# A change to a kernel

A Trainium2 kernel in raw Bass. Each change is traced through the code before it is run; then its result is given, and at the end why.

## The inputs

From the reference program:

~~~python
kernel_name = 'mk_decoder_postln_d1_seqx_r8_27a9ef'
~~~

The reference program's inputs, by name, type and shape:

~~~text
x: float32 [32, 128, 128]
ctx_1024: float32 [32, 128, 128]
L0_attn_W_in: float32 [512, 128]
L0_attn_conv_w: float32 [256, 1, 4]
L0_attn_conv_b: float32 [256]
L0_attn_W_x: float32 [96, 256]
L0_attn_W_dt: float32 [256, 64]
L0_attn_b_dt: float32 [256]
L0_attn_A_log: float32 [256, 16]
L0_attn_D_skip: float32 [256]
L0_attn_W_out: float32 [128, 256]
L0_xattn_W_Q: float32 [128, 128]
L0_xattn_W_K: float32 [128, 128]
L0_xattn_W_V: float32 [128, 128]
L0_xattn_W_O: float32 [128, 128]
L0_ffn_w_red: float32 [128, 16]
L0_ffn_wg: float32 [8, 16]
L0_ffn_w1: float32 [8, 128, 512]
L0_ffn_b1: float32 [8, 512]
L0_ffn_w2: float32 [8, 512, 128]
L0_ffn_b2: float32 [8, 128]
~~~

## The kernel

This version passes the check below. Parts that the changes do not touch are left out, as marked.

~~~python
from contextlib import ExitStack
import numpy as np
import concourse.bass as bass
from concourse import mybir
ALU = mybir.AluOpType
ACT = mybir.ActivationFunctionType
AX = mybir.AxisListType
F32 = mybir.dt.float32
BF16 = mybir.dt.bfloat16
I32 = mybir.dt.int32
U32 = mybir.dt.uint32
P = 128
NSEQ = 32
UB = 4
UN = NSEQ // UB
UT = UB * P
H, DH = 8, 16
HV = H // 2
EI, NST, RANK = 256, 16, 64
NE, FF = 8, 512
FC = FF // P
TOK = NSEQ * P
CAP = 2 * TOK
WROW = FF + FC
ROW = P + 2
NT = TOK // P + NE - 1
GT = 3
NG = NT // GT
QR = P // UB
EPS = 1e-5
def at_least(eng, sem, n):
    if isinstance(n, int) and n <= 0:
        return
    eng.wait_ge(sem, n)
class Chain:
    def __init__(self, eng, sem):
        self.eng, self.sem, self.done, self.n = eng, sem, 0, 0
    def __call__(self, ins):
        self.n += 1
        ins.then_inc(self.sem, 1)
        self.eng.wait_ge(self.sem, self.done + self.n)
    def enter(self, rounds, per_round):
        self.before, self.per_round = self.done + self.n, per_round
        self.done, self.n = self.before + rounds * per_round, 0
    def leave(self, rounds):
        assert self.n == self.per_round, f"a round has {self.n} steps"
        self.done, self.n = self.before + rounds * self.per_round, 0
def decoder_program(nc, x_t, x_tok, ctx_t, wz_t, wx_t, wdt_t, small, a_log, wout_t, wqkvo_t,
                    wred_t, wg, w1b, w2, b2, consts, out):
    ctx = ExitStack()
    with ctx:
        def sb(name, shape, dt=F32):
            return ctx.enter_context(nc.sbuf_tensor(name, shape, dt))
        def sem(name):
            return ctx.enter_context(nc.semaphore(name))
        lists = nc.dram_tensor("expert_lists", [(NE + 1) * CAP, ROW], F32, kind="Internal").ap()
        bias_parts = nc.dram_tensor("bias_parts", [3, NE * P], BF16, kind="Internal").ap()
        ps = ctx.enter_context(nc.psum_tensor("ps", [P, 8, 512], F32))
# ... lines 59 to 64 left out
        CW = 2 * P + HV + 32 + 4 + UN + 39 * 8 + 4
# ... lines 66 to 71 left out
        ids = cst[:, o:o + UB]; o += UB
        base = cst[:, o:o + UN]; o += UN
        tnum = cst[0:1, o:o + NT * NE]; o += NT * NE
        ones_c = cst[:, o:o + 1]; o += 4
# ... lines 76 to 91 left out
        VW = H * (2 * DH + DH)
# ... lines 93 to 104 left out
        BW = NE
        bf = sb("bf", [P, 3, BW]); bp = sb("bp", [P, 3, BW], BF16)
        bias = sb("bias", [P, NE * P], BF16)
        NX = 2 * GT
        xr = sb("xr", [P, NX, ROW]); w1t = sb("w1t", [P, NX, WROW]); xrT = sb("xrT", [P, GT, P])
        hp = sb("hp", [P, GT, FF]); hT = sb("hT", [P, GT, FF])
        rsd = sb("rsd", [P, NX, P]); ot = sb("ot", [P, NX, P])
        tix = sb("tix", [P, NX], U32)
        tnew = sb("tnew", [P, NX], U32)
        st3 = sb("st3", [P, NX, 6]); mv3 = sb("mv3", [P, 4, NX])
        ve3 = sb("ve3", [P, NX]); rs3 = sb("rs3", [P, NX]); nb3 = sb("nb3", [P, NX])
        S = {n: sem(n) for n in (
            "consts_in weights_in experts_in bias_in bias_out bias_back memset_done ones_done mix_rows mix_rows_copied "
            "delta_pre delta_raw exp_a exp_b ln_c dax yd_ready router_norm router_pow wg_turned wgT_ready "
            "router_mm "
            "z_ready z_copied z_scaled gate_ready g_ready mixed ln1_var ln1_rstd ln1_shift x1_ready x1_kept x1T_ready "
            "x1T_copied q_ready qbd_ready k_ready k_copied v_ready v_copied "
            "scores shifted exp_ready summed recip_ready attn_ready ctx_ready ctx_copied "
            "proj ln2_sum ln2_var ln2_rstd ln2_shift x2_ready x2T_ready x2T_copied logits diff_ready "
            "gate_exp onehot pos_ready idx_ready pads_out pad_ready counts table_ready "
            "dve act pool rowT rowT_copied hidden biased gelu y_ready res_ready var3 rstd3 "
            "shift3 out_ready ids_kept").split()}
        xt_in = [sem(f"xt_in{p}") for p in range(2)]
        xk_in = [sem(f"xk_in{p}") for p in range(2)]
        ct_in_s = [sem(f"ctx_in{p}") for p in range(2)]
        rows_out = [sem(f"rows_out{k}") for k in range(2 * UB)]
        rows_in = [sem(f"rows_in{k}") for k in range(NX)]
        w1_in = [sem(f"w1_in{k}") for k in range(NX)]
        final_out = [sem(f"final_out{k}") for k in range(NX)]
        def schedule(unit):
            for a in range(-2, UN + 2):
                unit(a)
        def mixer_out(u):
            return ps[:, 2, :] if u == 0 else W0
        def real(u):
            return 0 <= u < UN
        def schedule2(eng, group, chain=None, per_round=0):
            for n in range(5):
                group(n, n // 2, n % 2)
            with eng.Fori(2, NG // 2 - 1) as k:
                if chain:
                    chain.enter(k - 2, per_round)
                group(2 * k + 1, k, 1)
                group(2 * k + 2, k + 1, 0)
                if chain:
                    chain.leave(NG // 2 - 3)
            for n in range(NG - 2, NG + 2):
                group(n, n // 2, n % 2)
        block = ctx.enter_context(nc.Block())
        @block.sync
        def _(sp):
            def load(n):
                par, cols = n % 2, bass.ds(n * UT, UT)
                at_least(sp, S["z_ready"], 2 * (n - 1))
                sp.dma_start(xt[:, par, :], x_t[:, cols]).then_inc(xt_in[par], 16)
                at_least(sp, S["ln1_var"], n - 1)
                sp.dma_start(xk[:, par, :], x_tok[:, cols]).then_inc(xk_in[par], 16)
                at_least(sp, S["v_ready"], n - 1)
                sp.dma_start(ct_in[:, par, :], ctx_t[:, cols]).then_inc(ct_in_s[par], 16)
            sp.dma_start(wx[:, :, :], wx_t).then_inc(S["consts_in"], 16)
            sp.dma_start(wdt[:, :], wdt_t).then_inc(S["consts_in"], 16)
            sp.dma_start(sm[:, :], small).then_inc(S["consts_in"], 16)
            sp.dma_start(alog[:, :, :], a_log).then_inc(S["consts_in"], 16)
            sp.dma_start(cst[:, :], consts).then_inc(S["consts_in"], 16)
            sp.dma_start(wz[:, :], wz_t).then_inc(S["weights_in"], 16)
            load(0)
            sp.dma_start(wout[:, :, :], wout_t).then_inc(S["weights_in"], 16)
            sp.dma_start(wqkvo[:, :, :], wqkvo_t).then_inc(S["weights_in"], 16)
            sp.dma_start(wred[:, :], wred_t).then_inc(S["weights_in"], 16)
            sp.dma_start(wgs[:, :], wg).then_inc(S["weights_in"], 16)
            load(1)
            sp.dma_start(bf[:, 0, :], b2).then_inc(S["bias_in"], 16)
            sp.dma_start(w2s[:, :], w2).then_inc(S["experts_in"], 16)
            sp.wait_ge(S["bias_out"], 1)
            sp.dma_start(bias_parts.rearrange("k (p f) -> p k f", p=P), bp[:, :, :]).then_inc(S["bias_back"], 16)
            sp.wait_ge(S["bias_back"], 16)
            sp.wait_ge(S["memset_done"], 4)
            sp.dma_start(bias[0:3, :], bias_parts).then_inc(S["bias_back"], 16)
            for n in range(2, UN):
                load(n)
            sp.wait_ge(S["pad_ready"], 1)
            sp.wait_ge(S["counts"], 2)
            for e in range(NE // 2):
                at = sp.value_load(pad_at[0:1, e:e + 1], min_val=0, max_val=NE * CAP)
                sp.dma_start(lists[bass.ds(at, P), :], pad[:, :]).then_inc(S["pads_out"], 16)
            sp.wait_ge(S["table_ready"], 1)
            first = sp.value_load(tab[0:1, 0, 0:1], min_val=0, max_val=NE * CAP)
            for n, q in enumerate(rows_out):
                sp.wait_ge(q, 16 * (UN // 2 + n // UB))
            sp.wait_ge(S["pads_out"], 16 * NE)
            def group(n, k, par):
                if isinstance(n, int) and n >= NG:
                    return
                for s in range(GT):
                    t = n * GT + s
                    slot = par * GT + s
                    if not (isinstance(n, int) and n < 2):
                        at_least(sp, S["res_ready"], t - NX + 1)
                    if isinstance(t, int) and t == 0:
                        at = first
                    else:
                        at = sp.value_load(tab[0:1, 0, bass.ds(t, 1)], min_val=0, max_val=NE * CAP)
                    sp.dma_start(xr[:, slot, :], lists[bass.ds(at, P), :]).then_inc(rows_in[slot], 16)
                    row = at // CAP * P
                    sp.dma_start(w1t[:, slot, :], w1b[bass.ds(row, P), :]).then_inc(w1_in[slot], 16)
            group(0, 0, 0)
            group(1, 0, 1)
            with sp.Fori(1, (NG + 1) // 2 - 1) as k:
                group(2 * k, k, 0)
                group(2 * k + 1, k, 1)
            group(NG - 1, NG // 2, 0)
        @block.tensor
        def _(pe):
            mm, tr = nc.tensor.matmul, nc.tensor.transpose
            pe.wait_ge(S["consts_in"], 80)
            pe.wait_ge(S["ones_done"], 1)
            for c in range(2):
                mm(W0[:, 0:96], ones_f[:, :], wx[:, c, :], start=(c == 0), stop=(c == 1))
            for c in range(2):
                last = mm(W1[0:RANK, 0:1], wx[:, c, 0:RANK], ones_f[:, 0:1], start=(c == 0), stop=(c == 1))
            last.then_inc(S["mix_rows"], 1)
            pe.wait_ge(S["mix_rows_copied"], 1)
            for c in range(2):
                last = mm(W2[:, c:c + 1], wdt[:, c * P:(c + 1) * P], dlt[:, :], start=True, stop=True)
            last.then_inc(S["delta_raw"], 1)
            def router():
                pe.wait_ge(S["router_norm"], 2)
                pe.wait_ge(S["weights_in"], 80)
                tr(CT[0:16, 0:NE], g8[:, 0:16], ident[0:NE, 0:NE]).then_inc(S["wg_turned"], 1)
                pe.wait_ge(S["wgT_ready"], 1)
                mm(CT[:, 16:16 + NE], wred[:, :], wgT[:, :], start=True, stop=True).then_inc(S["router_mm"], 1)
            def front(u):
                if real(u):
                    par = u % 2
                    at_least(pe, S["ln1_var"], u)
                    at_least(pe, S["x2T_copied"], u - 3)
                    mm(W0, wz[:, 0:P], xt[:, par, :], start=True, stop=True).then_inc(S["z_ready"], 1)
            def back(u):
                if real(u):
                    par = u % 2
                    pe.wait_ge(xt_in[par], (u // 2 + 1) * 16)
                    if u == 0:
                        pe.wait_ge(S["weights_in"], 80)
                    at_least(pe, S["z_copied"], 2 * u)
                    at_least(pe, S["v_copied"], u - 1)
                    mm(W1, wz[:, P:2 * P], xt[:, par, :], start=True, stop=True).then_inc(S["z_ready"], 1)
            def mix(u):
                if real(u):
                    pe.wait_ge(S["g_ready"], u + 1)
                    for b in range(UB):
                        for c in range(2):
                            last = mm(mixer_out(u)[:, b * P:(b + 1) * P], g[:, c, b * P:(b + 1) * P], wout[:, c, :],
                                      start=(c == 0), stop=(c == 1))
                    last.then_inc(S["mixed"], 1)
            def turn_x1(u):
                if real(u):
                    pe.wait_ge(S["x1_ready"], u + 1)
                    pe.wait_ge(S["z_copied"], 2 * min(u + 2, UN))
                    for b in range(UB):
                        last = tr(W1[:, b * P:(b + 1) * P], x1[:, b, :], ident)
                    last.then_inc(S["x1T_ready"], 1)
            def keys(u):
                if real(u):
                    pe.wait_ge(S["x1T_copied"], u + 1)
                    pe.wait_ge(ct_in_s[u % 2], (u // 2 + 1) * 16)
                    mm(W1, wqkvo[:, 1, :], ct_in[:, u % 2, :], start=True, stop=True).then_inc(S["k_ready"], 1)
            def queries(u):
                if real(u):
                    pe.wait_ge(S["x1T_copied"], u + 1)
                    at_least(pe, S["ln2_sum"], u - 1)
                    if u == 0:
                        pe.wait_ge(S["router_mm"], 1)
                    mm(W2, wqkvo[:, 0, :], x1T[:, :], start=True, stop=True).then_inc(S["q_ready"], 1)
            def values(u):
                if real(u):
                    pe.wait_ge(S["k_copied"], u + 1)
                    for b in range(UB):
                        last = mm(W1[:, b * P:(b + 1) * P], ct_in[:, u % 2, b * P:(b + 1) * P],
                                  wqkvo[:, 2, :], start=True, stop=True)
                    last.then_inc(S["v_ready"], 1)
            def score(u, j):
                if real(u):
                    i = UB * u + j
                    if j == 0:
                        pe.wait_ge(S["qbd_ready"], u + 1)
                        pe.wait_ge(S["k_copied"], u + 1)
                    if i == 1:
                        pe.wait_ge(S["ln1_var"], 1)
                    at_least(pe, S["recip_ready"], i - 1)
                    for hh in range(2):
                        half = slice(hh * P // 2, (hh + 1) * P // 2)
                        last = mm(ps[:, 2 * (j % 2) + hh, :], kt[half, j, :], qbd[half, u % 2, :, j, :],
                                  start=True, stop=True)
                    last.then_inc(S["scores"], 1)
            def head_sum(u, j):
                if real(u):
                    pe.wait_ge(S["exp_ready"], UB * u + j + 1)
                    for h in range(H):
                        last = mm(ps[:, 2 * (j % 2), 0:P], ident, E[:, j, h, :], start=(h == 0), stop=(h == H - 1))
                    last.then_inc(S["summed"], 1)
            def context(u, j):
                if real(u):
                    pe.wait_ge(S["attn_ready"], UB * u + j + 1)
                    if j == 0:
                        pe.wait_ge(S["v_copied"], u + 1)
                        at_least(pe, S["ctx_copied"], u)
                    for odd in range(2):
# ... lines 312 to 317 left out
            def project(u):
                if real(u):
                    pe.wait_ge(S["ctx_copied"], u + 1)
                    at_least(pe, S["diff_ready"], u)
                    pe.wait_ge(S["qbd_ready"], min(u + 2, UN))
                    for b in range(UB):
                        last = mm(W2[:, b * P:(b + 1) * P], ctT[:, b, :], wqkvo[:, 3, :],
                                  start=True, stop=True)
                    last.then_inc(S["proj"], 1)
            def turn_x2(u):
                if real(u):
                    pe.wait_ge(S["x2_ready"], u + 1)
                    pe.wait_ge(S["ln1_var"], min(u + 4, UN))
                    for t in range(UB):
                        last = tr(W0[:, t * P:(t + 1) * P], x2[:, u % 2, t, 0:P], ident)
                    last.then_inc(S["x2T_ready"], 1)
            def route_logits(u):
                if real(u):
                    pe.wait_ge(S["x2T_copied"], u + 1)
                    pe.wait_ge(S["qbd_ready"], min(u + 3, UN))
                    pe.wait_ge(S["ln2_sum"], u + 1)
                    for t in range(UB):
                        last = mm(W2[:, t * NE:(t + 1) * NE], x2T[:, t, :], wr[:, :], start=True, stop=True)
                    last.then_inc(S["logits"], 1)
            def positions(u):
                if real(u):
                    pe.wait_ge(S["onehot"], u + 1)
                    pe.wait_ge(S["shifted"], min(UB * (u + 2) + 2, UB * UN))
                    kw = dict(skip_group_check=True)
                    pos = ps[:, 3, 0:UB * NE]
# ... lines 348 to 380 left out
            schedule(unit)
            pe.wait_ge(S["idx_ready"], UN)
            mm(W0[:, 0:NE], ones_b[:, :], seen[:, 1, :], start=True, stop=True).then_inc(S["counts"], 1)
            XT = ps[:, 0, 0:P]
            pe.wait_ge(S["table_ready"], 1)
            pe.wait_ge(S["experts_in"], 16)
            pe.wait_ge(S["bias_back"], 32)
            def turn_rows(t, k, slot):
                pe.wait_ge(rows_in[slot], 16 * (k + 1))
                at_least(pe, S["rowT_copied"], t)
                tr(XT, xr[:, slot, 0:P], ident).then_inc(S["rowT"], 1)
            turn_rows(0, 0, 0)
            def group(n, k, par):
                whole = isinstance(n, int)
                for s in range(GT):
                    t = n * GT + s
                    if not whole or t < NT:
                        slot = par * GT + s
                        pe.wait_ge(w1_in[slot], 16 * (k + 1))
                        if not whole or t >= GT:
                            at_least(pe, S["biased"], t - GT + 1)
                        pe.wait_ge(S["rowT_copied"], t + 1)
                        for c in range(FC):
                            last = mm(ps[:, 1 + s, c * P:(c + 1) * P], w1t[:, slot, c * P:(c + 1) * P],
                                      xrT[:, s, :], start=True, stop=True)
                        last.then_inc(S["hidden"], 1)
                    if not whole or t + 1 < NT:
                        if s < 2:
                            turn_rows(t + 1, k, par * GT + s + 1)
                        else:
                            turn_rows(t + 1, k if par == 0 else k + 1, (1 - par) * GT)
                    if not whole or (2 <= t < NT + 2):
                        sc = (s - 2) % GT
                        e = pe.value_load(tab[0:1, 1, bass.ds(t - 2, 1)], min_val=0, max_val=NE - 1)
                        Y = ps[:, 4 + (par * GT + s) % 2, 0:P]
                        if not whole or t > 3:
                            at_least(pe, S["res_ready"], t - 3)
                        mm(Y, ones3[:, :], bias[:, bass.ds(e * P, P)], start=True, stop=False)
                        pe.wait_ge(S["gelu"], t - 1)
                        for c in range(FC):
                            last = mm(Y, hT[:, sc, c * P:(c + 1) * P], w2s[:, bass.ds(e * FF + c * P, P)],
                                      start=False, stop=(c == FC - 1))
                        last.then_inc(S["y_ready"], 1)
            schedule2(pe, group)
        @block.scalar
        def _(act):
            A = nc.scalar.activation
# ... lines 428 to 436 left out
            def exps(u, j):
                if real(u):
                    act.wait_ge(S["shifted"], UB * u + j + 1)
                    A(E[:, j, :, :], E[:, j, :, :], ACT.Exp).then_inc(S["exp_ready"], 1)
            def z_copy(u):
                if real(u):
                    act.wait_ge(S["z_ready"], 2 * u + 2)
                    at_least(act, S["g_ready"], u)
                    if u < 2:
                        A(sg[:, :, :], ps[:, 4:6, :], ACT.Tanh, scale=0.5).then_inc(S["gate_ready"], 1)
                    else:
                        A(zs[:, :, :], ps[:, 4:6, :], ACT.Identity).then_inc(S["z_copied"], 1)
            def z_tanh(u):
                if real(u) and u >= 2:
                    A(sg[:, :, :], ps[:, 4:6, :], ACT.Tanh, scale=0.5).then_inc(S["z_copied"], 1)
            def gate(u):
                if real(u) and u >= 2:
                    act.wait_ge(S["z_copied"], 2 * u + 2)
                    A(sg[:, :, :], sg[:, :, :], ACT.Identity, bias=ones_c).then_inc(S["gate_ready"], 1)
            def normed_x1(u):
                if real(u):
                    act.wait_ge(S["ln1_shift"], u + 1)
                    at_least(act, S["x1T_ready"], u)
                    at_least(act, S["x1_kept"], u)
                    for b in range(UB):
                        last = A(x1[:, b, :], xs[:, b, :], ACT.Identity, bias=nb[:, b:b + 1], scale=rs[:, b:b + 1])
                    last.then_inc(S["x1_ready"], 1)
            def copy_x1T(u):
                if real(u):
                    act.wait_ge(S["x1T_ready"], u + 1)
                    at_least(act, S["q_ready"], u)
                    A(x1T[:, :], W1, ACT.Identity).then_inc(S["x1T_copied"], 1)
            def head_queries(u):
                if real(u):
                    act.wait_ge(S["q_ready"], u + 1)
                    at_least(act, S["scores"], UB * (u - 1))
                    for v_ in range(HV):
                        last = A(qbd[:, u % 2, v_, :, :], W2, ACT.Identity, scale=hmask[:, v_:v_ + 1])
                    last.then_inc(S["qbd_ready"], 1)
            def copy_keys(u):
                if real(u):
                    act.wait_ge(S["k_ready"], u + 1)
                    at_least(act, S["scores"], UB * u)
                    A(kt[:, :, :], W1, ACT.Identity).then_inc(S["k_copied"], 1)
            def copy_values(u):
                if real(u):
                    act.wait_ge(S["v_ready"], u + 1)
                    at_least(act, S["ctx_ready"], UB * (u - 1))
                    if u < 2:
                        act.wait_ge(S["memset_done"], 5)
                    A(vbd[:, u % 2, :, :].rearrange("p b (h w) -> p b h w", w=3 * DH)[:, :, :, 0:DH],
                      W1, ACT.Identity).then_inc(S["v_copied"], 1)
            def copy_context(u):
                if real(u):
                    act.wait_ge(S["ctx_ready"], UB * (u + 1))
                    at_least(act, S["proj"], u)
                    A(ctT[:, :, :], CT, ACT.Identity).then_inc(S["ctx_copied"], 1)
            def normed_x2(u):
                if real(u):
                    act.wait_ge(S["ln2_shift"], u + 1)
                    if u >= 2:
                        for t in range(UB):
                            act.wait_ge(rows_out[u % 2 * UB + t], 16 * ((u + 1) // 2))
                    A(x2[:, u % 2, :, P + 1], ids, ACT.Identity, bias=base[:, u:u + 1])
                    for b in range(UB):
                        last = A(x2[:, u % 2, b, 0:P], xs2[:, b, :], ACT.Identity, bias=nb2[:, b:b + 1],
                                 scale=rs2[:, b:b + 1])
                    last.then_inc(S["x2_ready"], 1)
            def copy_x2T(u):
                if real(u):
                    act.wait_ge(S["x2T_ready"], u + 1)
                    at_least(act, S["logits"], u)
                    A(x2T[:, :, :], W0, ACT.Identity).then_inc(S["x2T_copied"], 1)
            def route_exp(u):
                if real(u):
                    act.wait_ge(S["diff_ready"], u + 1)
                    A(er[:, :, :], df[:, :, :], ACT.Exp).then_inc(S["gate_exp"], 1)
# ... lines 514 to 532 left out
            for e in range(NE // 2, NE):
                at = act.value_load(pad_at[0:1, e:e + 1], min_val=0, max_val=NE * CAP)
                act.dma_start(lists[bass.ds(at, P), :], pad[:, :]).then_inc(S["pads_out"], 16)
            def copy_rows(t, n, s, slot):
                act.wait_ge(S["rowT"], t + 1)
                if not isinstance(t, int) or t >= GT:
                    at_least(act, S["hidden"], t - GT + 1)
                if not isinstance(t, int) or t >= NX:
                    at_least(act, S["ids_kept"], n - 1)
                A(tnew[:, slot:slot + 1], xr[:, slot, P + 1:ROW], ACT.Identity)
                A(xrT[:, s, :], ps[:, 0, 0:P], ACT.Identity).then_inc(S["rowT_copied"], 1)
            copy_rows(0, 0, 0, 0)
            def group(n, k, par):
                whole = isinstance(n, int)
                for s in range(GT):
                    t = n * GT + s
                    if not whole or t + 1 < NT:
                        copy_rows(t + 1, n + (s + 1) // GT, (s + 1) % GT, (par * GT + s + 1) % NX)
                    if not whole or t < NT:
                        act.wait_ge(S["biased"], t + 1)
                        if not whole or t >= GT:
                            at_least(act, S["y_ready"], t - GT + 1)
                        A(hT[:, s, :], hp[:, s, :], ACT.Gelu).then_inc(S["gelu"], 1)
                    if s < 2 and (not whole or 2 <= n):
                        act.wait_ge(S["shift3"], n - 1)
                        for slot in range(par * GT + s, par * GT + 2 * s + 1):
                            if not whole or n >= 4:
                                act.wait_ge(final_out[slot], 16 * (k - 1))
                            A(ot[:, slot, :], rsd[:, slot, :], ACT.Identity, bias=nb3[:, slot:slot + 1],
                              scale=rs3[:, slot:slot + 1]).then_inc(S["out_ready"], 1)
            schedule2(act, group)
        @block.vector
        def _(dve):
            V = nc.vector
# ... lines 567 to 639 left out
            def variance(st, mv, ve, done):
                V.tensor_tensor(mv[:, 1], st[:, :, 1], st[:, :, 4], ALU.subtract)
                link(V.scalar_tensor_tensor(mv[:, 2], st[:, :, 2], P * EPS, st[:, :, 5], ALU.add, ALU.add))
                V.scalar_tensor_tensor(mv[:, 0], mv[:, 1], 0.5, st[:, :, 1], ALU.mult, ALU.subtract)
                link(V.scalar_tensor_tensor(mv[:, 3], mv[:, 1], 0.25, mv[:, 1], ALU.mult, ALU.mult))
                V.scalar_tensor_tensor(ve, mv[:, 2], 1.0 / P, mv[:, 3], ALU.mult, ALU.add).then_inc(done, 1)
            def layer_norm(xs, st, mv, ve, done):
                for b in range(UB):
                    last = V.bn_stats(st[:, b, :], xs[:, b, :])
                link(last)
                variance(st, mv, ve[:, :], done)
            lg = W2[:, 0:UB * NE].rearrange("p (t e) -> p t e", t=UB)
            pos = ps[:, 3, 0:UB * NE].rearrange("p (t e) -> p t e", t=UB)
            def maximum(u, j):
                if real(u):
                    dve.wait_ge(S["scores"], UB * u + j + 1)
                    pp = 2 * (j % 2)
                    link(V.tensor_reduce(mx[:, j % 2, :], ps[:, pp:pp + 2, :].rearrange("p g (h q) -> p q (g h)", h=4),
                                         AX.X, ALU.max))
            def shift(u, j):
                if real(u):
                    pp = 2 * (j % 2)
                    at_least(dve, S["ctx_ready"], UB * u + j - 3)
                    V.tensor_tensor(E[:, j, :, :], ps[:, pp:pp + 2, :].rearrange("p g (h q) -> p (g h) q", h=4),
                                    mx[:, j % 2, :].unsqueeze(1).to_broadcast([P, H, P]),
                                    ALU.subtract).then_inc(S["shifted"], 1)
            def inverse(u, j):
                if real(u):
                    i = UB * u + j
                    dve.wait_ge(S["summed"], i + 1)
                    at_least(dve, S["attn_ready"], i - 1)
                    V.reciprocal(re[:, j % 2, :], ps[:, 2 * (j % 2), 0:P]).then_inc(S["recip_ready"], 1)
            def last_weights():
                jj = UB - 1
                dve.wait_ge(S["recip_ready"], UB * UN)
                V.tensor_tensor(E[:, jj, :, :], E[:, jj, :, :],
                                re[:, jj % 2, :].unsqueeze(1).to_broadcast([P, H, P]), ALU.mult)
                dve.wait_ge(S["attn_ready"], UB * UN - 1)
                V.tensor_copy(mx[0:1, 0, 0:1], re[0:1, jj % 2, 0:1]).then_inc(S["attn_ready"], 1)
            def early_gate(u):
                dve.wait_ge(S["gate_ready"], u + 1)
                V.scalar_tensor_tensor(zs[:, :, :], sg[:, :, :], 1.0, ps[:, 4:6, :], ALU.add,
                                       ALU.mult).then_inc(S["z_copied"], 2)
            def ln1(u):
                if real(u):
                    dve.wait_ge(S["mixed"], u + 1)
                    dve.wait_ge(xk_in[u % 2], 16 * (u // 2 + 1))
                    at_least(dve, S["x1_ready"], u)
                    link(V.tensor_tensor(xs[:, :, :], mixer_out(u).rearrange("p (b d) -> p b d", b=UB),
                                         xk[:, u % 2, :].rearrange("p (b d) -> p b d", b=UB), ALU.add))
                    layer_norm(xs, st, mv, ve, S["ln1_var"])
            def keep_x1(u):
                if real(u):
                    dve.wait_ge(S["x1_ready"], u + 1)
                    V.tensor_copy(x1r[:, u % 2, :, :], x1[:, :, :]).then_inc(S["x1_kept"], 1)
            def ln2(u):
                if real(u):
                    dve.wait_ge(S["proj"], u + 1)
                    at_least(dve, S["x2_ready"], u)
                    dve.wait_ge(S["x1_kept"], u + 1)
                    V.tensor_tensor(xs2[:, :, :], W2.rearrange("p (b d) -> p b d", b=UB),
                                    x1r[:, u % 2, :, :], ALU.add).then_inc(S["ln2_sum"], 1)
                    dve.wait_ge(S["ln2_sum"], u + 1)
                    layer_norm(xs2, st2, mv2, ve2, S["ln2_var"])
            def best_logit(u):
                if real(u):
                    dve.wait_ge(S["logits"], u + 1)
                    link(V.tensor_reduce(r4[:, 0, :], lg, AX.X, ALU.max))
                    V.tensor_tensor(df[:, :, :], lg, r4[:, 0, :].unsqueeze(2).to_broadcast([P, UB, NE]),
                                    ALU.subtract).then_inc(S["diff_ready"], 1)
            def choose(u):
                if real(u):
                    dve.wait_ge(S["diff_ready"], u + 1)
                    link(V.scalar_tensor_tensor(rk[:, :, :].rearrange("p t e -> p (t e)"),
                                                df[:, :, :].rearrange("p t e -> p (t e)"), 0.0, rank,
                                                ALU.is_ge, ALU.mult))
                    link(V.tensor_reduce(r4[:, 1, :], rk[:, :, :], AX.X, ALU.max))
                    link(V.tensor_tensor(oh[:, :, :], rank.rearrange("p (t e) -> p t e", t=UB),
                                         r4[:, 1, :].unsqueeze(2).to_broadcast([P, UB, NE]), ALU.is_equal))
                    V.tensor_reduce(cu[:, :], oh[:, :, :].rearrange("p t e -> p e t"), AX.X,
                                    ALU.add).then_inc(S["onehot"], 1)
            def own_positions(u):
                if real(u):
                    dve.wait_ge(S["pos_ready"], u + 1)
                    link(V.tensor_tensor(pr[:, :, :], pos, oh[:, :, :], ALU.mult))
            def places(u):
                if real(u):
                    par = u % 2
                    dve.wait_ge(S["onehot"], u + 1)
                    V.tensor_tensor(seen[:, par, :], seen[:, 1 - par, :], cu[:, :], ALU.add)
                    link(V.tensor_reduce(r4[:, 2, :], pr[:, :, :], AX.X, ALU.add))
                    link(V.scalar_tensor_tensor(r4[:, 3, :], r4[:, 1, :], float(-CAP), r4[:, 2, :],
                                                ALU.mult, ALU.add))
                    dve.wait_ge(S["gate_exp"], u + 1)
                    link(V.tensor_reduce(r4[:, 4, :], er[:, :, :], AX.X, ALU.add))
                    V.reciprocal(x2[:, par, :, P], r4[:, 4, :])
                    V.tensor_scalar(idx[:, par, :], r4[:, 3, :], float(NE * CAP), None,
                                    ALU.add).then_inc(S["idx_ready"], 1)
            def unit(a):
                if a < 0:
                    early_gate(a + 2)
                if a == -2:
                    router()
                maximum(a, 0)
                shift(a, 0)
                best_logit(a - 2)
                maximum(a, 1)
                choose(a - 2)
                shift(a, 1)
                keep_x1(a)
                inverse(a, 0)
                own_positions(a - 2)
                ln2(a - 1)
                inverse(a, 1)
                maximum(a, 2)
                shift(a, 2)
                maximum(a, 3)
                shift(a, 3)
                ln1(a + 2)
                inverse(a, 2)
                places(a - 2)
                inverse(a, 3)
                if a == UN - 1:
                    last_weights()
            schedule(unit)
            dve.wait_ge(S["counts"], 1)
            link(V.tensor_copy(cn[:, 0, :], W0[:, 0:NE]))
            link(V.tensor_scalar(cn[0:1, 1, :], rank[0:1, 0:NE], float(-CAP), float(NE * CAP), ALU.mult, ALU.add))
            V.tensor_tensor(pad_at[:, :], cn[0:1, 1, :], cn[0:1, 0, :], ALU.add).then_inc(S["counts"], 1)
            link(V.tensor_scalar(cn[0:1, 3, :], cn[0:1, 0, :], float(P - 1), 1.0 / P, ALU.add, ALU.mult))
            link(V.tensor_scalar(cni[:, :], cn[0:1, 3, :], 1.0 / 256 - 0.5, None, ALU.add))
            link(V.tensor_copy(cn[0:1, 4, :], cni[:, :]))
            link(V.tensor_tensor_scan(cn[0:1, 5, :], cn[0:1, 4, :], cn[0:1, 4, :], 0.0, ALU.add, ALU.bypass))
            g3 = ge[:, :, :].rearrange("p k (t e) -> p k t e", e=NE)
            link(V.tensor_tensor(g3[:, 0], tnum.rearrange("p (t e) -> p t e", e=NE),
                                 cn[0:1, 5, :].unsqueeze(1).to_broadcast([1, NT, NE]), ALU.is_ge))
            link(V.tensor_reduce(tb[:, 0, :], g3[:, 0], AX.X, ALU.add))
            link(V.tensor_tensor(g3[:, 1], g3[:, 0],
                                 cn[0:1, 4, :].unsqueeze(1).to_broadcast([1, NT, NE]), ALU.mult))
            link(V.tensor_reduce(tb[:, 1, :], g3[:, 1], AX.X, ALU.add))
            link(V.tensor_tensor(tb[:, 2, :], tnum.rearrange("p (t e) -> p t e", e=NE)[:, :, 0], tb[:, 1, :], ALU.subtract))
            link(V.tensor_scalar(tb[:, 3, :], tb[:, 0, :], float(CAP), None, ALU.mult))
            link(V.scalar_tensor_tensor(tb[:, 4, :], tb[:, 2, :], float(P), tb[:, 3, :], ALU.mult, ALU.add))
            link(V.tensor_scalar(tab[:, 0, :], tb[:, 4, :], float(NE * CAP), None, ALU.min))
            V.tensor_scalar(tab[:, 1, :], tb[:, 0, :], float(NE - 1), None, ALU.min).then_inc(S["table_ready"], 1)
            def group(n, k, par):
                whole = isinstance(n, int)
                for s in range(GT):
                    t = n * GT + s
                    if s == 0 and (not whole or n >= 2):
                        dve.wait_ge(S["rstd3"], n - 1)
                        lo, hi = par * GT, par * GT + GT
                        V.tensor_tensor(nb3[:, lo:hi], mv3[:, 0, lo:hi], rs3[:, lo:hi],
                                        ALU.mult).then_inc(S["shift3"], 1)
                    if not whole or t < NT:
                        slot = par * GT + s
                        dve.wait_ge(S["hidden"], t + 1)
                        if not whole or t >= GT:
                            at_least(dve, S["gelu"], t - GT + 1)
                        V.tensor_tensor(hp[:, s, :].rearrange("p (c q) -> p c q", c=FC),
                                        ps[:, 1 + s, :].rearrange("p (c q) -> p c q", c=FC),
                                        w1t[:, slot, FF:WROW].unsqueeze(2).to_broadcast([P, FC, P]),
                                        ALU.add).then_inc(S["biased"], 1)
                    if not whole or 2 <= t < NT + 2:
                        slot = (par * GT + s - 2) % NX
                        dve.wait_ge(S["y_ready"], t - 1)
                        if not whole or t - 2 >= NX:
                            at_least(dve, S["out_ready"], t - 2 - NX + 1)
                        V.scalar_tensor_tensor(rsd[:, slot, :], ps[:, 4 + slot % 2, 0:P], xr[:, slot, P:P + 1],
                                               xr[:, slot, 0:P], ALU.mult, ALU.add).then_inc(S["res_ready"], 1)
                        dve.wait_ge(S["res_ready"], t - 1)
                        link(V.bn_stats(st3[:, slot, :], rsd[:, slot, :]))
                    if s == 1 and (not whole or 1 <= n <= NG):
                        lo = (1 - par) * GT
                        variance(st3[:, lo:lo + GT, :], mv3[:, :, lo:lo + GT], ve3[:, lo:lo + GT], S["var3"])
                        if not whole or n >= 3:
                            for slot in range(lo, lo + GT):
                                dve.wait_ge(final_out[slot], 16 * (k if par == 1 else k - 1))
                        V.tensor_copy(tix[:, lo:lo + GT], tnew[:, lo:lo + GT]).then_inc(S["ids_kept"], 1)
            schedule2(dve, group, link, VECTOR_STEPS_2)
        @block.gpsimd
        def _(pool):
            G = nc.gpsimd
            G.memset(ones3[:, :], 0.0).then_inc(S["memset_done"], 1)
            pool.wait_ge(S["memset_done"], 1)
            G.memset(ones3[0:3, :], 1.0).then_inc(S["memset_done"], 1)
            G.iota(tailx[:, :], pattern=[[QR, UB]], base=NE * CAP, channel_multiplier=1).then_inc(S["memset_done"], 1)
            G.memset(bias[:, :], 0.0).then_inc(S["memset_done"], 1)
            G.memset(vbd[:, 0, :, :], 0.0)
            pool.wait_ge(S["router_norm"], 1)
            G.tensor_tensor(g8[:, 17:18], g8[:, 16:17], g8[:, 19:20], ALU.pow).then_inc(S["router_pow"], 1)
            G.memset(vbd[:, 1, :, :], 0.0).then_inc(S["memset_done"], 1)
            pool.wait_ge(S["pad_ready"], 1)
            pool.wait_ge(S["memset_done"], 5)
            for t in range(UB):
                G.indirect_dma_start(out=lists, out_offset=bass.IndirectOffsetOnAxis(ap=tailx[:, t:t + 1], axis=0),
                                     in_=pad[0:QR, :], in_offset=None).then_inc(rows_out[UB + t], 16)
            def normalize(u, j):
                if real(u) and (u, j) != (UN - 1, UB - 1):
                    pool.wait_ge(S["recip_ready"], UB * u + j + 1)
                    G.tensor_tensor(E[:, j, :, :], E[:, j, :, :],
                                    re[:, j % 2, :].unsqueeze(1).to_broadcast([P, H, P]),
                                    ALU.mult).then_inc(S["attn_ready"], 1)
            def scale_z(u):
                if real(u):
                    pool.wait_ge(S["z_copied"], 2 * u + 1 if u >= 2 else 2 * u + 2)
                    if u == 0:
                        pool.wait_ge(S["yd_ready"], 1)
                    scaled = g if u < 2 else zs
                    if u < 2:
                        at_least(pool, S["mixed"], u)
                    for c in range(2):
                        last = G.tensor_tensor(scaled[:, c, :].rearrange("p (b l) -> p b l", b=UB),
                                               zs[:, c, :].rearrange("p (b l) -> p b l", b=UB),
                                               yd[:, c, :].unsqueeze(1).to_broadcast([P, UB, P]), ALU.mult)
                    last.then_inc(S["g_ready"] if u < 2 else S["z_scaled"], 1)
            def gate(u):
                if real(u) and u >= 2:
                    pool.wait_ge(S["z_scaled"], u - 1)
                    pool.wait_ge(S["gate_ready"], u + 1)
                    at_least(pool, S["mixed"], u)
                    G.tensor_tensor(g[:, :, :], zs[:, :, :], sg[:, :, :], ALU.mult).then_inc(S["g_ready"], 1)
            def ln1_power(u):
                if real(u):
                    pool.wait_ge(S["ln1_var"], u + 1)
                    at_least(pool, S["x1_ready"], u)
                    G.tensor_tensor(rs[:, :], ve[:, :], mh[:, :], ALU.pow).then_inc(S["ln1_rstd"], 1)
                    pool.wait_ge(S["ln1_rstd"], u + 1)
                    G.tensor_tensor(nb[:, :], mv[:, 0], rs[:, :], ALU.mult).then_inc(S["ln1_shift"], 1)
            def ln2_power(u):
                if real(u):
                    pool.wait_ge(S["ln2_var"], u + 1)
                    at_least(pool, S["x2_ready"], u)
                    G.tensor_tensor(rs2[:, :], ve2[:, :], mh[:, :], ALU.pow).then_inc(S["ln2_rstd"], 1)
                    pool.wait_ge(S["ln2_rstd"], u + 1)
                    G.tensor_tensor(nb2[:, :], mv2[:, 0], rs2[:, :], ALU.mult).then_inc(S["ln2_shift"], 1)
            def scatter(u):
                if real(u):
                    pool.wait_ge(S["idx_ready"], u + 1)
                    for t in range(UB):
                        G.indirect_dma_start(
                            out=lists, out_offset=bass.IndirectOffsetOnAxis(ap=idx[:, u % 2, t:t + 1], axis=0),
                            in_=x2[:, u % 2, t, :], in_offset=None).then_inc(rows_out[u % 2 * UB + t], 16)
            def unit(a):
                scale_z(a + 2)
                ln2_power(a - 1)
                gate(a + 2)
                normalize(a, 0)
                normalize(a, 1)
                ln1_power(a + 2)
                normalize(a, 2)
                normalize(a, 3)
                scatter(a - 2)
            schedule(unit)
            def group(n, k, par):
                whole = isinstance(n, int)
                def power():
                    if not whole or 1 <= n <= NG:
                        lo = (1 - par) * GT
                        pool.wait_ge(S["var3"], n)
                        if not whole:
                            pool.wait_ge(S["out_ready"], (n - 1) * GT)
                        G.tensor_tensor(rs3[:, lo:lo + GT], ve3[:, lo:lo + GT], mh[:, 0:GT],
                                        ALU.pow).then_inc(S["rstd3"], 1)
                if not whole or n < NG:
                    power()
                if not whole or 2 <= n:
                    if whole:
                        pool.wait_ge(S["out_ready"], (n - 1) * GT)
                    for s in range(GT):
                        slot = par * GT + s
                        G.indirect_dma_start(
                            out=out, out_offset=bass.IndirectOffsetOnAxis(ap=tix[:, slot:slot + 1], axis=0),
                            in_=ot[:, slot, :], in_offset=None, bounds_check=TOK - 1,
                            oob_is_err=False).then_inc(final_out[slot], 16)
                if whole and n >= NG:
                    power()
            schedule2(pool, group)
            for slot in range(NX):
                pool.wait_ge(final_out[slot], 16 * ((NG + (slot < GT)) // 2))
            for n, q in enumerate(rows_out):
                pool.wait_ge(q, 16 * (UN // 2 + n // UB))
            pool.wait_ge(S["pads_out"], 16 * NE)
            pool.wait_ge(S["bias_back"], 32)
VECTOR_STEPS_2 = 10
def constants():
    f = np.float32
    p = np.arange(P)
    hmask = (p[:, None] // DH % HV == np.arange(HV)[None, :]).astype(f) * f(DH ** -0.5)
    rank = np.tile(NE - np.arange(NE), UB)[None, :].repeat(P, 0).astype(f)
    ids = (p[:, None] + P * np.arange(UB)[None, :]).astype(f)
    base = np.tile(UT * np.arange(UN), (P, 1)).astype(f)
    tnum = np.repeat(np.arange(NT), NE)[None, :].repeat(P, 0).astype(f)
    before = (p[:, None] < p[None, :]).astype(f)
    rest = np.zeros((P, 4), f)
    rest[:, 0], rest[:, 1] = 1.0, -0.5
    return np.ascontiguousarray(np.concatenate(
        [np.eye(P, dtype=f), before, hmask, rank, ids, base, tnum, rest], 1))
def kernel(x, ctx_1024, L0_attn_W_in, L0_attn_conv_w, L0_attn_conv_b, L0_attn_W_x, L0_attn_W_dt,
           L0_attn_b_dt, L0_attn_A_log, L0_attn_D_skip, L0_attn_W_out, L0_xattn_W_Q, L0_xattn_W_K,
           L0_xattn_W_V, L0_xattn_W_O, L0_ffn_w_red, L0_ffn_wg, L0_ffn_w1, L0_ffn_b1, L0_ffn_w2, L0_ffn_b2):
    import concourse.bacc as bacc
    from concourse.bass_utils import run_bass_kernel_spmd
    def c(a):
        return np.ascontiguousarray(a)
    x, ctx_1024 = np.asarray(x), np.asarray(ctx_1024)
    chunks = lambda a: c(np.asarray(a).reshape(2, P, -1).transpose(1, 0, 2))
    t = lambda a: np.asarray(a).T
    w1, w2, b1 = np.asarray(L0_ffn_w1), np.asarray(L0_ffn_w2), np.asarray(L0_ffn_b1)
    ins = {
        "x_t": c(x.transpose(2, 0, 1).reshape(P, TOK)),
        "x_tok": c(x.transpose(1, 0, 2).reshape(P, TOK)),
        "ctx_t": c(ctx_1024.transpose(2, 0, 1).reshape(P, TOK)),
        "wz_t": c(t(L0_attn_W_in)[:, EI:]),
        "wx_t": chunks(t(L0_attn_W_x)),
        "wdt_t": c(t(L0_attn_W_dt)),
        "small": c(np.concatenate([np.asarray(L0_attn_b_dt).reshape(2, P).T,
                                   np.asarray(L0_attn_D_skip).reshape(2, P).T], 1)),
        "a_log": chunks(L0_attn_A_log),
        "wout_t": chunks(t(L0_attn_W_out)),
        "wqkvo_t": c(np.stack([t(L0_xattn_W_Q), t(L0_xattn_W_K), t(L0_xattn_W_V), t(L0_xattn_W_O)], 1)),
        "wred_t": c(t(L0_ffn_w_red)),
        "wg": c(np.asarray(L0_ffn_wg)),
        "w1b": c(np.concatenate([np.concatenate([w1, b1.reshape(NE, FC, P).transpose(0, 2, 1)], 2).reshape(NE * P, WROW),
                                 np.zeros((P, WROW), np.float32)], 0)),
        "w2": c(w2.reshape(NE, FC, P, P).transpose(2, 0, 1, 3).reshape(P, NE * FC * P)),
        "b2": c(np.asarray(L0_ffn_b2).reshape(P, NE)),
        "consts": constants(),
    }
    nc = bacc.Bacc("TRN2", target_bir_lowering=False, num_devices=1)
    args = [nc.dram_tensor("in_" + n, a.shape, mybir.dt.from_np(a.dtype), kind="ExternalInput").ap()
            for n, a in ins.items()]
    out = nc.dram_tensor("out", [TOK, P], F32, kind="ExternalOutput").ap()
    decoder_program(nc, *args, out)
    r = run_bass_kernel_spmd(nc, [{"in_" + n: a for n, a in ins.items()}], core_ids=[0])
    return r.results[0]["out"].reshape(NSEQ, P, P)
~~~

## The check

Each version is built for the chip and then run in the instruction-level simulator with its race detector on. The run must end, and the outputs must be finite and agree with the reference within bounds. A version can fail by a data race, a semaphore race, a deadlock, NaN or inf, wrong values, a read of memory that it has not written, or a refusal by the build. The simulator fills memory that was never written with NaN and refuses most reads of bytes that still belong to an earlier tile. The race detector takes semaphore waits and drains, with what follows from them, as order. Queue order serves between TensorE's matmuls and transposes, except in the row-tile case below; on another engine it does not order a compute instruction's write after an earlier compute instruction's read, whatever the distance. It also counts as data races, when nothing orders them, two engines on one PSUM bank and 32-partition quadrant, reads included; two matmuls from different row tiles of one tiling mode into one bank and quadrant; and two Pool instructions in which different Q7 cores both read or both write the same 16 partitions, the cores being counted from each operand's start partition. A wait on an engine's compute instruction covers its earlier compute instructions. Most reads of SBUF or PSUM bytes last written under another tensor's name are refused, padding included.

## Change 1, to the kernel above

~~~diff
--- before.py
+++ after.py
@@ -213,6 +213,9 @@
                 group(2 * k, k, 0)
                 group(2 * k + 1, k, 1)
             group(NG - 1, NG // 2, 0)
+            sp.wait_ge(S["bias_back"], 32)
+            for slot in range(NX):
+                sp.wait_ge(final_out[slot], 16 * ((NG + (slot < GT)) // 2))
         @block.tensor
         def _(pe):
             mm, tr = nc.tensor.matmul, nc.tensor.transpose
@@ -786,11 +789,6 @@
                 whole = isinstance(n, int)
                 for s in range(GT):
                     t = n * GT + s
-                    if s == 0 and (not whole or n >= 2):
-                        dve.wait_ge(S["rstd3"], n - 1)
-                        lo, hi = par * GT, par * GT + GT
-                        V.tensor_tensor(nb3[:, lo:hi], mv3[:, 0, lo:hi], rs3[:, lo:hi],
-                                        ALU.mult).then_inc(S["shift3"], 1)
                     if not whole or t < NT:
                         slot = par * GT + s
                         dve.wait_ge(S["hidden"], t + 1)
@@ -901,26 +899,29 @@
                             pool.wait_ge(S["out_ready"], (n - 1) * GT)
                         G.tensor_tensor(rs3[:, lo:lo + GT], ve3[:, lo:lo + GT], mh[:, 0:GT],
                                         ALU.pow).then_inc(S["rstd3"], 1)
-                if not whole or n < NG:
-                    power()
-                if not whole or 2 <= n:
-                    if whole:
-                        pool.wait_ge(S["out_ready"], (n - 1) * GT)
-                    for s in range(GT):
+                        pool.wait_ge(S["rstd3"], n)
+                        G.tensor_tensor(nb3[:, lo:lo + GT], mv3[:, 0, lo:lo + GT], rs3[:, lo:lo + GT],
+                                        ALU.mult).then_inc(S["shift3"], 1)
+                def emit(*steps):
+                    pool.wait_ge(S["ids_kept"], n - 1)
+                    for s in steps:
                         slot = par * GT + s
                         G.indirect_dma_start(
                             out=out, out_offset=bass.IndirectOffsetOnAxis(ap=tix[:, slot:slot + 1], axis=0),
                             in_=ot[:, slot, :], in_offset=None, bounds_check=TOK - 1,
                             oob_is_err=False).then_inc(final_out[slot], 16)
-                if whole and n >= NG:
+                if whole and n >= NG - 1:
+                    pool.wait_ge(S["out_ready"], (n - 1) * GT)
+                    emit(0, 1)
                     power()
+                    emit(2)
+                else:
+                    power()
+                    if not whole or 2 <= n:
+                        if whole:
+                            pool.wait_ge(S["out_ready"], (n - 1) * GT)
+                        emit(0, 1, 2)
             schedule2(pool, group)
-            for slot in range(NX):
-                pool.wait_ge(final_out[slot], 16 * ((NG + (slot < GT)) // 2))
-            for n, q in enumerate(rows_out):
-                pool.wait_ge(q, 16 * (UN // 2 + n // UB))
-            pool.wait_ge(S["pads_out"], 16 * NE)
-            pool.wait_ge(S["bias_back"], 32)
 VECTOR_STEPS_2 = 10
 def constants():
     f = np.float32
~~~

### Trace

**Step 1. Inventory of the diff.**
- SP tail: gains waits on `bias_back` 32 and on all six `final_out`.
- DVE `group`: loses the `rstd3` wait and the `nb3` product with its `shift3` increment.
- Pool `power()`: gains a wait on `rstd3` at n and the product `nb3 = mv3[:, 0] * rs3` on `lo:lo+GT`, incrementing `shift3`.
- Pool `emit`: new `ids_kept >= n - 1` wait, then scatters.
- Pool order: for n >= 12, emit(0, 1), power, emit(2); otherwise power, then emit.
- Pool tail: loses the waits on `final_out`, `rows_out`, `pads_out`, `bias_back`.

Constants: NT = 32 + 7 = 39, GT = 3, NG = 13, NX = 6. `schedule2` runs n = 0..4 whole, Fori k = 2, 3, 4 for n = 5..10, then 11..14 whole.

**Step 2. Do the SP tail waits reach their values?** Emissions happen at n = 2..14. Slots 0..2 get even n (2, 4, ..., 14), seven times. Slots 3..5 get 3, 5, ..., 13, six times. The wait `(NG + (slot < GT)) // 2` gives 14 // 2 = 7 and 13 // 2 = 6. `bias_back` reaches 32 from two SP DMAs. The removed `rows_out` and `pads_out` waits still stand on SP before its row loads, with the same numbers. Every DMA is awaited by some engine before the block ends. Closed.

**Step 3. Does the chain count on DVE still hold?** The removed product was not wrapped in `link`. A group has three `link(V.bn_stats...)` and two links in `variance`, so 5, and a round of two groups has 10 = `VECTOR_STEPS_2`. Closed.

**Step 4. Counts and reads of the new Pool product.** Power at n handles the slots of group n-1, after `pool.wait_ge(S["var3"], n)`. DVE increments `var3` once per n = 1..13, so n is met by DVE group n. `mv[:, 0]` is written before that increment, and the second link in `variance` waits past it. `rs3` is written by the pow and read after `rstd3 >= n`, with one increment per power call: n = 1 gives 1, n = 13 gives 13. Operands are SBUF, fp32, [128, 3], starting at partition 0 for both instructions, so each Q7 core keeps its own partitions, and the semaphore wait stands between them, as the Trainium skill's GPSIMD page requires where cores cross. Legal and ordered.

**Step 5. Does ACT still see `rs3`, `nb3` and `rsd`?** ACT group n waits `shift3 >= n - 1`. That is Pool's product at n-1, which follows the pow through the `rstd3` wait. Tiles of group n-2 are written to `rsd` in DVE group n-2 (s = 2) and n-1 (s = 0, 1), before the variance of group n-1, so `var3` carries them. Closed.

**Step 6. Can Pool overwrite `nb3` or `rs3` before ACT has read them?** Power at n writes the slots that ACT group n-1 read, so `out_ready >= 3(n-2)` is needed. n = 3: Pool group 2 had waited for 3, needed 3. n = 4: group 3 had waited for 6. n = 5..10: the in-loop wait is 3(n-1), stronger. n = 11: group 10 waited 27, needed 27. n = 12: the wait before `emit(0, 1)` is 33, needed 30. n = 13: 36, needed 33. Pool's earlier read of `rs3` is also behind these waits, since ACT had waited on `shift3`.

**Step 7. DVE no longer waits for Pool through `rstd3`. Can `variance` overwrite `mv3` or `ve3` while Pool reads them?** Pool power n reads slots rewritten by DVE variance in group n+2. At s = 1 of that group DVE first waits `out_ready >= t - 2 - NX + 1`, with t = 3(n+2)+1, which is 3n. That many increments means ACT group n+1 is done, and it had waited `shift3 >= n`, Pool's product of power n. Trips: DVE group 3 (t = 10) waits 3, so `shift3 >= 1`; group 7 (t = 22) waits 15, so `shift3 >= 5`; group 13 (t = 40) waits 33, so `shift3 >= 11`. The wait is printed before `if s == 1`, so it precedes the variance writes. Closed by that line for `mv3` and `ve3` alike.

**Step 8. DVE's own reuse.** The last variance read of `mv[:, 2]` and `mv[:, 3]` is unlinked, but later `link` waits in the next group cover it before the same slots are rewritten two groups on. Losing the `rstd3` wait opens nothing.

**Step 9. Are the scatter indices ready?** Previously DVE's place in the `shift3` path put the `tix` copy before ACT. Now `shift3` follows only `var3`, which precedes `V.tensor_copy(tix...)`. Emit at n uses tiles of group n-2, copied in DVE group n-1, whose `ids_kept` is n-1. `pool.wait_ge(S["ids_kept"], n - 1)` matches: 1 at n = 2, 6 at n = 7, 13 at n = 14. Closed. In the other direction DVE waits `final_out`: group 12 wants 80 on slots 3..5, emissions 3, 5, 7, 9, 11; group 13 wants 96 on slots 0..2, emissions 2..12, including the late slot 2.

**Step 10. Deadlock at the reordered end.**
- Pool 12 waits `out_ready` 33. ACT group 12 needs `shift3` 11 (Pool 11), `final_out[0..2]` 80 (emissions 2..10) and `biased` 38. DVE at t = 37 needs no later Pool step: its rsd wait there is 30.
- Pool 12 power needs `var3` 12, from DVE group 12, without `final_out` ahead of it in that group; group 11's wait was 80 on slots 0..2, met by emission 10.
- Pool 13 waits 36: ACT 13 needs `shift3` 12, given by power 12, and `final_out[3..5]` 80, given by Pool 11. `ids_kept` 12 is DVE group 12. Its power needs `var3` 13; DVE 13's rsd wait is 33.
- Pool 14 waits 39: ACT 14 needs `shift3` 13 and `final_out[0..2]` 96, both issued. Power at 14 does nothing, as 14 > NG.

In the loop, trip n = 5: power waits `var3` 5 and `out_ready` 12; ACT 5 needs `shift3` 4 from Pool 4 and `final_out[3..5]` 16 from Pool 3. No cycle.

**Step 11. Semaphore races.** `shift3` now has one incrementer, Pool. Two scatters on one `final_out[slot]` are ordered: ACT waits the earlier full count, `16 * (k - 1)`, before writing `ot`, and Pool waits `out_ready` before the next. The full-multiple-of-16 waits accord with the Trainium skill's DMA page. None of the waits that the change adds is met by mixed increments.

**Step 12. Weighing.** No fault follows from the printed lines; the omitted sections are outside the altered stage. The riskiest new access is Pool's read of `mv3[:, 0, lo:lo+GT]` against the DVE variance two groups later, closed by DVE's `out_ready` wait through ACT's `shift3` wait. The next is the early `tix` read, closed by the new `ids_kept` wait. The forecast is a pass.

Verdict before the run: it passes the check (chance of passing: 93 in 100).

### Result

The version passed the check.

## Why change 1 passed

A near version failed with a data race:

~~~text
RaceCondition: Single-core race (core 0)
READ(tix) without proper synchronization with prior op WRITE(tix) which is DVE instruction #642, but this READ is only synchronized with DVE instructions through #641.
Prior Instruction I-5475 : DVE TensorCopy wait:S[final_out2]>=96 out=[dt.uint32@tix_set:[[6, 128], [1, 3]]] in=[dt.uint32@tnew_set:[[6, 128], [1, 3]]]  update:S[ids_kept]++1
[cut]
~~~

From that version to this one:

~~~diff
--- before.py
+++ after.py
@@ -904,4 +904,5 @@
                                         ALU.mult).then_inc(S["shift3"], 1)
                 def emit(*steps):
+                    pool.wait_ge(S["ids_kept"], n - 1)
                     for s in steps:
                         slot = par * GT + s
~~~

The easiest place to break was the read of `tix` by the last scatters. Before the change, DVE computed `nb3` itself, after `V.tensor_copy(tix...)` of the previous group. `shift3`, and through it ACT and `out_ready`, therefore carried the copy. Now `shift3` comes from Pool after `var3`, and the copy follows `var3`.

Up to n = 13 other waits still cover the copy. Below n = 12, `power()` waits `var3 >= n` before the scatter, and DVE group n lies after the copy of group n-1. At n = 12 and 13, `out_ready` 33 and 36 follow ACT's `biased` waits 38 and 39, both after the needed copy.

At n = 14 neither exists: `power()` does nothing, and `biased` stops at 39, in DVE group 12. `out_ready` 39 leads back to `shift3` 13 and `var3` 13, but the copy comes next.

The message fits. `wait:S[final_out2]>=96` and three `tix` entries identify the copy of DVE group 13, #642, while the read is covered only through #641, likely the `var3` instruction. The reader is not named; likely it is the scatter at n = 14. `pool.wait_ge(S["ids_kept"], n - 1)`, 13 there, closes it. The rule, that only semaphore waits and drains order engines, comes from the check's text.

The trace in hindsight. The forecast was right. Step 9 decided it: `shift3` "follows only `var3`", the copy comes after, and `ids_kept` 13 at n = 14 matches the copy in group 13. Steps 7 and 6 close the `mv3`, `ve3`, `nb3` and `rs3` reuse, and step 10 the end order: 33, 36 and 39 on `out_ready`, 80 and 96 on `final_out` recount correctly. Step 9 did not say that only n = 14 depends on the new wait. The pass settles the doubts about deadlock and index order in the simulator; a run on a chip is not run. Step 9 rested on no left-out lines.

To carry over. When a computation moves from one engine to another, list what else its old place on the queue ordered, here the `tix` copy, and check the last trips, where other waits such as `biased` have stopped.
